# A change to a kernel

A Trainium2 kernel in raw Bass. Each change is traced through the code before it is run; then its result is given, and at the end why.

## The inputs

From the reference program:

~~~python
kernel_name = 'mk_seq_postln_d2_jaxref_r4_7ae0bc'
~~~

The reference program's inputs, by name, type and shape:

~~~text
L0_attn_x: float32 [2, 1024, 512]
L0_attn_cos: float32 [1024, 32]
L0_attn_sin: float32 [1024, 32]
L0_attn_Wq: float32 [512, 512]
L0_attn_Wk: float32 [512, 512]
L0_attn_Wv: float32 [512, 512]
L0_attn_Wo: float32 [512, 512]
L0_ffn_gate_up_packed: int32 [2816, 64]
L0_ffn_gate_up_scales: float16 [4, 2816]
L0_ffn_down_packed: int32 [512, 176]
L0_ffn_down_scales: float16 [11, 512]
L1_attn_Wq: float32 [32, 512]
L1_attn_Wk: float32 [32, 512]
L1_attn_Wog: float32 [512, 512]
L1_attn_Wig: float32 [512, 512]
L1_attn_Wo: float32 [512, 512]
L1_attn_g_norm_w: float32 [512]
L1_ffn_router_weight: float32 [512]
L1_ffn_router_bias: float32 [1]
L1_ffn_w1: float32 [512, 2048]
L1_ffn_b1: float32 [2048]
L1_ffn_w2: float32 [2048, 512]
L1_ffn_b2: float32 [512]
~~~

## The kernel

This version passes the check below. Parts that the changes do not touch are left out, as marked.

~~~python
from contextlib import ExitStack
import concourse.bass as bass
from concourse import mybir
F32 = mybir.dt.float32
F32R = mybir.dt.float32r
F16 = mybir.dt.float16
I32 = mybir.dt.int32
U16 = mybir.dt.uint16
ALU = mybir.AluOpType
ACT = mybir.ActivationFunctionType
AX = mybir.AxisListType
ds = bass.ds
P = 128
NB = 2
T = 1024
C = 512
KC = C // P
BLK = 512
TB = BLK // P
NBLK = NB * T // BLK
HEADS = 16
DH = C // HEADS
HG = P // DH
# ... lines 24 to 27 left out
DN_SLOTS = 8
SIGN_AND_MAGNITUDE = -0x72000000
FP16_UNBIAS = 16384.0
def three_products(pe, out, lh, ll, rh, rl, first, last):
    pe.matmul(out, lh, rh, start=first, stop=False)
    pe.matmul(out, ll, rh, start=False, stop=False)
    return pe.matmul(out, lh, rl, start=False, stop=last)
# ... lines 35 to 50 left out
class Constants:
    def __init__(self, nc, ctx):
        def sb(name, shape, dt=F32):
            return ctx.enter_context(nc.sbuf_tensor(name, shape, dt))
        self.ident = sb("ident", [P, P])
        self.ones = sb("ones", [P, P])
        self.before = sb("before", [P, P])
        self.head_mask = sb("head_mask", [P, P])
# ... lines 59 to 62 left out
        self.steps = ctx.enter_context(nc.semaphore("const_steps"))
        self.ready = ctx.enter_context(nc.semaphore("const_ready"))
    def make_ones(self, pool):
        pool.memset(self.ones[:, :], 1.0).then_inc(self.steps, 1)
        pool.wait_ge(self.steps, 1)
    def make(self, pool):
        k = 1
        def done(ins):
            nonlocal k
            k += 1
            ins.then_inc(self.steps, 1)
            pool.wait_ge(self.steps, k)
# ... lines 75 to 92 left out
        pool.affine_select(out=v, in_=v, compare_op=ALU.is_ge, fill=0.0, base=DH - 1,
                           pattern=[[DH, HG], [0, DH]], channel_multiplier=-1).then_inc(self.ready, 1)
class Carried:
    def __init__(self, nc, ctx):
# ... lines 97 to 99 left out
        ctx.enter_context(nc.sbuf_tensor("arena", [P, size // 4], F32))
        self.ps = ctx.enter_context(nc.psum_tensor("ps", [P, 8, 512], F32))
        put = self.put
        self.x = [put(f"x{n}", [P, TB, C], 8 * n) for n in range(NBLK)]
        self.xt_hi = [put(f"xt_hi{i}", [P, KC, BLK], 32 + 16 * i, F32R) for i in range(2)]
        self.xt_lo = [put(f"xt_lo{i}", [P, KC, BLK], 40 + 16 * i, F32R) for i in range(2)]
        self.xt_raw = [put(f"xt_raw{i}", [P, KC, BLK], 40 + 16 * i) for i in range(2)]
# ... lines 107 to 116 left out
    def put(self, name, shape, at, dt=F32):
        return self.nc.alloc_sbuf_tensor_at(name, shape, dt, offset=self.at + int(at * 1024))
def linear_attention(nc, x_in, xT, wT, gu_packed, gu_scales, dn_packed, dn_scales, dn_parts, carried, const):
    ctx, sems = ExitStack(), []
    with ctx:
        def sb(name, shape, dt=F32):
            return ctx.enter_context(nc.sbuf_tensor(name, shape, dt))
        def sem(name):
            sems.append(nc.alloc_semaphore(name))
            return sems[-1]
        put = carried.put
        x, xt_hi, xt_lo, xt_raw = carried.x, carried.xt_hi, carried.xt_lo, carried.xt_raw
        gu_val, dn_val, gu_scale, shift = carried.gu_val, carried.dn_val, carried.gu_scale, carried.shift
# ... lines 130 to 137 stand in the diff
        q_at = [[184, 96], [184, 116]]
        q_hi_at = [[20, 192], [108, 192]]
# ... lines 140 to 145 left out
        kv = [put(f"a_kv{b}", [P, KC, P], q_at[b][1]) for b in range(NB)]
        kvt_hi = [put(f"a_kvt_hi{b}", [P, KC, P], q_at[b][1] + 2, F32R) for b in range(NB)]
        kvt_lo = [put(f"a_kvt_lo{b}", [P, KC, P], q_at[b][1] + 4, F32R) for b in range(NB)]
        k_sum = [put(f"a_k_sum{b}", [P, KC, PAD + P // SEL], (28.25, 148)[b]) for b in range(NB)]
# ... lines 150 to 152 left out
                                                for i, name in enumerate(("all", "hi", "lo")))
        SLOTS_A = 6
# ... lines 155 to 162 stand in the diff
        st = [sb(f"a_st{i}", [P, 6]) for i in range(3)]
        mv = [sb(f"a_mv{i}", [P, 2]) for i in range(3)] + [carried.last_mv]
        off = [sb(f"a_off{i}", [P, 1]) for i in range(2)]
        filler = sb("a_filler", [P, 1])
# ... lines 167 to 177 stand in the diff
            return 2 if b == NB - 1 and t == NT - 2 else t % 2
# ... lines 179 to 185 stand in the diff
        s_xt = [sem(f"a_xt_loaded{n}") for n in range(NBLK)]
        s_xth = sem("a_xt_hi_done")
        s_xtl = sem("a_xt_lo_done")
        s_x2l = sem("a_third_xt_lo_done")
# ... lines 190 to 197 left out
        s_dss = sem("a_dn_scale_parts_stored")
        s_pk = [sem(f"a_packed_loaded{i}") for i in range(len(nib_at))]
# ... lines 200 to 221 stand in the diff
        s_mh = sem("a_merged_hi_done")
        s_ml = sem("a_merged_lo_done")
# ... lines 224 to 230 left out
        s_r = sem("a_residual_added")
# ... lines 232 to 241 left out
        NGU = 2 * IT
        NCHUNK = NGU + DN_SLOTS
        def nib_slot(n):
            return n % SLOTS_A if n < LATE_CHUNK else 4 + (n - LATE_CHUNK) % SLOTS_B
# ... lines 246 to 249 left out
        def _(sp):
            def packed(n):
                i = nib_slot(n)
                held = use_of_slot(n)[1]
                if held is not None:
                    sp.wait_ge(s_v, held + 1)
                elif n >= LATE_CHUNK:
                    sp.wait_ge(s_y, NT)
                if n < NGU:
                    for kk in range(KC):
                        sp.dma_start(nib[i][:, kk * P:(kk + 1) * P], gu_packed[:, kk, n * P:(n + 1) * P].unsqueeze(1)
                                     .to_broadcast([P // NIB, NIB, P])).then_inc(s_pk[i], 16)
                else:
# ... lines 263 to 268 stand in the diff
                first, last = TB * n + tiles[0], TB * n + tiles[-1] + 1
# ... lines 270 to 278 stand in the diff
            packed(2)
            sp.dma_start(w_raw[WQ][:, :, :], wT[WQ]).then_inc(s_w[0], 16)
            for n in range(3, 6):
                packed(n)
            sp.dma_start(w_raw[WO][:, :, :], wT[WO]).then_inc(s_w[1], 16)
# ... lines 284 to 291 stand in the diff
            packed(LATE_CHUNK)
            packed(LATE_CHUNK + 1)
            sp.wait_ge(s_v, LATE_CHUNK)
            rows_of(1, range(TB), s_xr[1])
            sp.wait_ge(s_q, KC)
# ... lines 297 to 306 stand in the diff
            rows_of(3, range(TB - 1, TB), s_xr3)
            sp.wait_ge(s_dss, 32)
            sp.wait_ge(s_xr3, 16)
        @block.scalar
        def _(act):
            def x_high(n):
# ... lines 313 to 315 left out
                act.activation(xt_hi[n % 2][:, :, :], xt_raw[n % 2][:, :, :], ACT.Copy).then_inc(s_xth, 1)
            def weight_high(i):
                act.wait_ge(s_w[i - WQ], 16)
                act.activation(w_hi[i][:, :, :], w_raw[i][:, :, :], ACT.Copy).then_inc(s_wh[i], 1)
            def values(n):
                act.wait_ge(s_n2, n + 1)
                if n >= LATE_CHUNK:
                    act.wait_ge(s_y, NT)
                out = gu_val[:, n, :, :].rearrange("p k o -> p (k o)") if n < NGU else dn_val[:, n - NGU, :]
# ... lines 325 to 355 stand in the diff
                act.wait_ge(s_m, KC * b + g + 1)
                act.activation(m_hi[b][g][:, :], ps[:, GROUP + g, :], ACT.Copy).then_inc(s_mh, 1)
            def query_high(b, h, g):
                act.wait_ge(s_qs, 2 * KC * b + KC * h + g + 1)
                act.activation(q_hi[b][h][:, g, :], q[b][h][:, g, :], ACT.Copy).then_inc(s_qh, 1)
            def normalise(b, t):
                i = NT * b + t
                r = x[2 * b + t // TB][:, t % TB, :]
                act.wait_ge(s_shf, i + 1)
                act.activation(r, r, ACT.Identity, bias=off[i % 2][:, :], scale=rstd[t % 2][:, :]).then_inc(s_out, 1)
# ... lines 366 to 378 stand in the diff
                for n in range(NT):
                    if b and n == 0:
# ... lines 381 to 387 stand in the diff
                        elif n == 1:
                            weight_high(WQ)
                        elif n == 3:
                            weight_high(WO)
                        elif n == 5:
                            act.wait_ge(s_gs, 16)
                            act.activation(gu_scale[:, :, :], gu_scale16[:, :, :], ACT.Copy).then_inc(s_gsc, 1)
                    elif n == 0:
# ... lines 396 to 413 stand in the diff
                if b:
# ... lines 415 to 417 left out
                query_exp(b, 1, 2)
# ... lines 419 to 421 left out
                query_exp(b, 1, 3)
# ... lines 423 to 426 left out
                for g in range(KC):
# ... lines 428 to 433 stand in the diff
            def done(ins):
# ... lines 435 to 438 left out
            def x_low(n):
                dve.wait_ge(s_xth, n)
                dve.tensor_tensor(xt_lo[n % 2][:, :, :], xt_raw[n % 2][:, :, :], xt_hi[n % 2][:, :, :].bitcast(F32),
                                  ALU.subtract).then_inc(s_xtl, 1)
            def weight_low(i):
                dve.wait_ge(s_wh[i], 1)
                dve.tensor_tensor(w_lo[i][:, :, :], w_raw[i][:, :, :], w_hi[i][:, :, :].bitcast(F32), ALU.subtract).then_inc(s_wl[i], 1)
# ... lines 446 to 451 left out
            def keys(b, n):
# ... lines 453 to 485 stand in the diff
            def inverse(b, h):
                dve.wait_ge(s_z, 2 * b + h + 1)
                dve.wait_ge(s_bc, 2 * b + h)
                done(dve.tensor_scalar(inv[b][:, :], ps[:, SMALL, 0:P], 1e-6, None, ALU.add))
                dve.reciprocal(inv[b][:, :], inv[b][:, :]).then_inc(s_zi, 1)
            def normalised(b, h, g):
                dve.wait_ge(s_bc, 2 * b + h + 1)
                dve.tensor_tensor(q[b][h][:, g, :], ps[:, GROUP + g, :], q[b][h][:, g, :], ALU.mult).then_inc(s_qs, 1)
            def query_low(b, h, g):
                dve.wait_ge(s_qh, 2 * KC * b + KC * h + g + 1)
                dve.tensor_tensor(q_lo[b][h][:, g, :], q[b][h][:, g, :], q_hi[b][h][:, g, :].bitcast(F32), ALU.subtract).then_inc(s_ql, 1)
            def rows_low(c):
                dve.wait_ge(s_fh, c + 1)
                dve.tensor_tensor(xt_lo[0][:, c, :], ps[:, ROWS_T, :], xt_hi[0][:, c, :].bitcast(F32), ALU.subtract).then_inc(s_fl, 1)
            def residual(b, t):
                i = NT * b + t
# ... lines 502 to 505 left out
                dve.tensor_tensor(r, ps[:, Y_BANK[b][t], :], r, ALU.add).then_inc(s_r, 1)
            def statistics(b, t):
                i = NT * b + t
                n, u = 2 * b + t // TB, t % TB
                dve.wait_ge(s_r, i + 1)
# ... lines 511 to 515 left out
                dve.tensor_scalar(var[t % 2][:, :], mv[mv_of(b, t)][:, 1:2], LN_EPS, None, ALU.add).then_inc(s_var, 1)
# ... lines 517 to 546 stand in the diff
                        elif n == 2:
                            weight_low(WQ)
                        elif n == 4:
                            weight_low(WO)
                        elif n == 6:
# ... lines 552 to 555 left out
                            dve.tensor_tensor(dn_scale_lo[:, :], dn_scale16[:, :], dn_scale_hi[:, :], ALU.subtract).then_inc(s_dsp, 1)
                    elif n == 1:
# ... lines 558 to 574 stand in the diff
                queries(b, 1, 1)
# ... lines 576 to 582 left out
                queries(b, 1, 2)
# ... lines 584 to 588 left out
                queries(b, 1, 3)
# ... lines 590 to 607 left out
            finish(1, 6)
# ... lines 609 to 617 stand in the diff
            for g in range(KC):
                pool.wait_ge(s_sel, g + 1)
                pool.affine_select(out=v, in_=v, compare_op=ALU.not_equal, fill=1.0, base=-g * P // KC,
                                   pattern=[[-SEL, TB], [-1, HG], [0, DH]], channel_multiplier=1).then_inc(s_sel, 1)
# ... lines 622 to 628 stand in the diff
                b, t = divmod(i, NT)
                scale = rstd[rstd_of(b, t)]
                pool.wait_ge(s_out, max(0, i - 1))
                pool.tensor_tensor(scale[:, :], var[i % 2][:, :], const.minus_half[:, 0:1], ALU.pow).then_inc(s_rstd, 1)
                if i < NB * NT - 2:
                    pool.wait_ge(s_rstd, i + 1)
                    pool.tensor_scalar(off[i % 2][:, :], mv[t % 3][:, 0:1], scale[:, :], -1.0, ALU.mult, ALU.mult).then_inc(s_shf, 1)
        @block.tensor
        def _(pe):
            def warm_up(count):
# ... lines 639 to 666 stand in the diff
                        pe.matmul(ps[:, k_bank(0, n), :], xt_hi[0][:, c, n * P:(n + 1) * P], w_hi[WK][:, c, :], start=c == 0, stop=False)
                    pe.wait_ge(s_x0l, c + 1)
                    for n in range(TB):
# ... lines 670 to 712 stand in the diff
                pe.wait_ge(s_ks, b + 1)
                pe.wait_ge(s_qr, 2 * KC * b + KC * (h + 1))
                if h == 0:
                    pe.wait_ge(s_kvl, b + 1)
                else:
                    pe.wait_ge(s_zi, 2 * b + 1)
                for t in range(TB):
                    for g in range(KC):
                        ins = pe.matmul(ps[g * DH:(g + 1) * DH, SMALL, 0:P], k_sum[b][:, g, PAD - SEL * t:PAD - SEL * t + DH],
                                        q[b][h][:, g, t * P:(t + 1) * P], start=(t == 0), stop=(t == TB - 1), skip_group_check=True)
                ins.then_inc(s_z, 1)
            def spread(b, h):
# ... lines 725 to 730 left out
                for t in range(TB):
                    for g in range(KC):
                        d = slice(g * DH, (g + 1) * DH)
                        ins = pe.matmul(ps[:, GROUP + g, t * P:(t + 1) * P], sel[d, t, :], inv[b][d, :], start=True, stop=True)
                ins.then_inc(s_bc, 1)
            def project_out(b, t):
# ... lines 737 to 743 left out
                elif t == 1 - b:
                    pe.wait_ge(s_qr, 2 * KC * b + KC + 3)
                elif t == 2:
                    pe.wait_ge(s_qr, 2 * KC * (b + 1))
                elif t == 3:
                    pe.wait_ge(s_zi, 2 * b + 2)
                else:
                    pe.wait_ge(s_r, NT * b + t - 3)
                for c in range(KC):
# ... lines 753 to 755 left out
                    ins = three_products(pe, ps[:, Y_BANK[b][t], :], q_hi[b][h][:, c, lhs], q_lo[b][h][:, c, lhs],
                                         m_hi[b][c][:, :], m_lo[b][c][:, :], c == 0, c == KC - 1)
                ins.then_inc(s_y, 1)
            def transpose_rows(c):
# ... lines 760 to 762 left out
                for t in range(TB):
                    ins = pe.transpose(ps[:, ROWS_T, t * P:(t + 1) * P], x[0][:, t, c * P:(c + 1) * P], const.ident[:, :])
                ins.then_inc(s_ft, 1)
            warm_up(WARM)
# ... lines 767 to 787 stand in the diff
                query(b, 1, 1)
# ... lines 789 to 791 left out
                query(b, 1, 2)
                if b:
                    transpose_rows(2)
                query(b, 1, 3)
# ... lines 796 to 801 left out
                for t in range(2, NT):
# ... lines 803 to 805 left out
class FinishRows:
    def __init__(self, nc, x, y, junk, const, sb, sem):
        self.x, self.y, self.junk, self.const = x, y, junk, const
# ... lines 809 to 820 left out
        self.s_r = sem("fresidual_added")
# ... lines 822 to 826 left out
    def take(self, act, b, t, y, s_dn):
        act.wait_ge(s_dn, IT * (b + 1))
        act.wait_ge(self.s_r, TB * b)
        act.activation(self.y[:, t, :], y, ACT.Copy).then_inc(self.s_ye, 1)
# ... lines 831 to 836 left out
    def mean_square(self, dve, b):
        dve.wait_ge(self.s_ss, TB * b + TB)
        dve.tensor_scalar(self.ms[:, :], self.ss[:, :], 1.0 / C, RMS_EPS, ALU.mult, ALU.add).then_inc(self.s_ms, 1)
    def inverse_rms(self, pool, b):
        pool.wait_ge(self.s_ms, b + 1)
        pool.tensor_tensor(self.rms[:, :], self.ms[:, :], self.const.minus_half[:, :], ALU.pow).then_inc(self.s_rms, 1)
    def residual(self, dve, b, t):
# ... lines 844 to 846 left out
        dve.scalar_tensor_tensor(out=x[:, t, :], in0=self.y[:, t, :], scalar=self.rms[:, t:t + 1], in1=x[:, t, :],
                                 op0=ALU.mult, op1=ALU.add).then_inc(self.s_r, 1)
    def statistics(self, dve, b, t):
        dve.wait_ge(self.s_r, TB * b + t + 1)
# ... lines 851 to 885 left out
def feed_forward_to_end(nc, carried, dn_packed, dn_parts, wqkT, wogT, wigT, woT, norm_w, router_w, router_b, x3, score,
# ... lines 887 to 889 left out
    with ctx:
        def sb(name, shape, dt=F32):
            return ctx.enter_context(nc.sbuf_tensor(name, shape, dt))
        def sem(name):
            sems.append(nc.alloc_semaphore(name))
            return sems[-1]
        WQK, WIG, WOG, WO = range(4)
        NW = 4
        REP = P // DK
        w_cols = [P, C, C, C]
        put = carried.put
        x, xt_hi, xt_lo = carried.x, carried.xt_hi, carried.xt_lo
# ... lines 902 to 917 left out
        w_raw = [put("gw_qk_raw", [P, KC, P], 192)] + [put("gw_raw", [P, KC, C], 64)] * 2 + [put("gwo_raw", [P, KC, C], 124)]
        w_hi = [put(f"gw_hi{i}", [P, KC, w_cols[i]], w_at[i][0], F32R) for i in range(NW)]
        w_lo = [put(f"gw_lo{i}", [P, KC, w_cols[i]], w_at[i][1], F32R) for i in range(NW)]
# ... lines 921 to 996 left out
        ps = carried.ps
# ... lines 998 to 1029 left out
        s_wh = sem("gw_hi_done")
        s_wl = sem("gw_lo_done")
# ... lines 1032 to 1034 left out
        s_xtl = sem("bxt_lo_done")
# ... lines 1036 to 1077 left out
        s_r = sem("gresidual_added")
# ... lines 1079 to 1258 left out
        def _(act):
# ... lines 1260 to 1265 left out
            def down_values(j):
# ... lines 1267 to 1269 left out
                act.activation(dn_val[:, j - DN_SLOTS, :], nib[j - DN_SLOTS][:, :].bitcast(F16)[:, 1:2 * C:2], ACT.Copy,
                               scale=FP16_UNBIAS).then_inc(s_dv, 1)
# ... lines 1272 to 1513 left out
        def _(dve):
# ... lines 1515 to 1619 left out
            def mask(n, t):
# ... lines 1621 to 2109 left out
        def _(pe):
# ... lines 2111 to 2242 left out
            def outputs(n, t):
# ... lines 2244 to 2255 left out
                for chunks_of_o in ((0, 1), (2, 3)) if n == 0 else (range(KC),):
                    for j in chunks_of_o:
                        bank, cols = out_at(n, j)
                        ins = pe.matmul(ps[:, bank, cols], x[n][:, t, j * P:(j + 1) * P], at[t % 2][:, :], start=True, stop=first)
                    if not first:
                        if n == 0 and 2 in chunks_of_o:
                            pe.wait_ge(s_two, t)
                        for j in chunks_of_o:
                            bank, cols = out_at(n, j)
# ... lines 2265 to 2505 left out
def transformer_two_layers(nc, x, xT, wqT, wkT, wvT, woT, gu_packed, gu_scales, dn_packed, dn_scales,
# ... lines 2507 to 2514 left out
    with ExitStack() as ctx:
        const = Constants(nc, ctx)
# ... lines 2517 to 2554 left out
    for name, value in laid_out.items():
# ... lines 2556 to 2561 left out
~~~

## The check

Each version is built for the chip and then run in the instruction-level simulator with its race detector on. The run must end, and the outputs must be finite and agree with the reference within bounds. A version can fail by a data race, a semaphore race, a deadlock, NaN or inf, wrong values, a read of memory that it has not written, or a refusal by the build. The simulator fills memory that was never written with NaN and refuses most reads of bytes that still belong to an earlier tile.

## Change 1, to the kernel above

~~~diff
--- before.py
+++ after.py
@@ -130,8 +130,8 @@
         WK, WV, WQ, WO = range(4)
         NT = T // P
         at_of_w = [(108, 116), (124, 132), (140, 160), (168, 176)]
-        w_hi = [put(f"a_w_hi{i}", [P, KC, C], at_of_w[i][0], F32R) for i in range(4)]
-        w_lo = [put(f"a_w_lo{i}", [P, KC, C], at_of_w[i][1], F32R) for i in range(4)]
+        w_hi = [None if i == WV else put(f"a_w_hi{i}", [P, KC, C], at_of_w[i][0], F32R) for i in range(4)]
+        w_lo = [None if i == WV else put(f"a_w_lo{i}", [P, KC, C], at_of_w[i][1], F32R) for i in range(4)]
         w_raw = [put(f"a_w_raw{i}", [P, KC, C], at_of_w[i][1]) for i in range(4)]
         SEL = 4
         PAD = 3 * SEL
@@ -155,8 +155,16 @@
         SLOTS_B, LATE_CHUNK = 6, 16
         nib_at = [8, 10, 12, 14, 16, 18, 192, 194, 196, 198]
         nib = [put(f"a_nib{i}", [P, C], at_, I32) for i, at_ in enumerate(nib_at)]
-        k = [put(f"a_k{i}", [P, C], 20 + 2 * i) for i in range(2)]
-        v1 = [put(f"a_v1_{i}", [P, HEADS, DH + 1], 24 + i * 66 / 32) for i in range(2)]
+        KB = 3
+        k_at = [(20, 24), (22, 26), (184, 186)]
+        k = [put(f"a_k{i}", [P, C], k_at[i][0]) for i in range(KB)]
+        k_lo = [put(f"a_k_lo{i}", [P, C], k_at[i][0], F32R) for i in range(KB)]
+        k_hi = [put(f"a_k_hi{i}", [P, C], k_at[i][1], F32R) for i in range(KB)]
+        k_acc = put("a_k_acc", [P, C], 190)
+        xr = [put(f"a_xr{i}", [P, C], 124 + 2 * i) for i in range(2)]
+        xr_lo = [put(f"a_xr_lo{i}", [P, C], 124 + 2 * i, F32R) for i in range(2)]
+        xr_hi = [put(f"a_xr_hi{i}", [P, C], 128 + 2 * i, F32R) for i in range(2)]
+        xk = put("a_xk", [P, KC, C], 124)
         gu_scale16 = put("a_gu_scale16", [P, 2 * IT, KC], 29, F16)
         e = put("a_e", [P, C], 30)
         lane = sb("a_lane", [P, 1], I32)
@@ -167,11 +175,12 @@
         var = [sb(f"a_var{i}", [P, 1]) for i in range(2)]
         rstd = [sb(f"a_rstd{i}", [P, 1]) for i in range(2)] + [carried.last_rstd]
         ps = carried.ps
-        KV, SMALL, PROJ, GROUP, ROWS_T = 0, 1, 4, 4, 0
-        Q_BANK = (2, 3, 2, 3)
+        SUMS, SMALL, PROJ, GROUP, ROWS_T = 0, 1, 4, 4, 0
         Y_BANK = ((0, 2, 3, 1, 0, 2, 3, 1), (2, 0, 3, 1, 2, 0, 3, 1))
         def k_bank(b, n):
-            return (PROJ, PROJ + 2, Q_BANK[0], Q_BANK[1])[n] if b == 0 and n < TB else PROJ + 2 * (n % 2)
+            return PROJ + n % TB
+        def q_bank(h, m):
+            return 2 + m % 2 if h else (4, 5, 6, 3)[m]
         def mv_of(b, t):
             return 3 if b == NB - 1 and t == NT - 2 else t % 3
         def rstd_of(b, t):
@@ -179,7 +188,11 @@
         s_x0 = [sem(f"a_first_xt_loaded{c}") for c in range(KC)]
         s_x0h = sem("a_first_xt_hi_done")
         s_x0l = sem("a_first_xt_lo_done")
-        s_kvw = [[sem(f"a_{name}_loaded{c}") for c in range(KC)] for name in ("wk", "wv")]
+        s_wk = [sem(f"a_wk_loaded{c}") for c in range(KC)]
+        s_wv = sem("a_wv_loaded")
+        s_xrl = [sem(f"a_row_tile_loaded{i}") for i in range(2)]
+        s_xrh = sem("a_row_tile_hi_done")
+        s_xrlo = sem("a_row_tile_lo_done")
         s_w = [sem(f"a_{name}_loaded") for name in ("wq", "wo")]
         s_wh = [sem(f"a_w_hi_done{i}") for i in range(4)]
         s_wl = [sem(f"a_w_lo_done{i}") for i in range(4)]
@@ -200,22 +213,25 @@
         s_n1 = sem("a_nibble_shifted")
         s_n2 = sem("a_nibble_masked")
         s_v = sem("a_values_done")
-        s_k0 = sem("a_first_k_projected")
-        s_proj = sem("a_k_v_projected")
+        s_proj = sem("a_k_projected")
         s_ek = sem("a_k_exp_done")
         s_k = sem("a_k_ready")
-        s_vr = sem("a_v_ready")
-        s_ones = sem("a_ones_ready")
-        s_kvt = sem("a_kv_tile_added")
+        s_kh = sem("a_k_hi_done")
+        s_kl = sem("a_k_lo_done")
+        s_ka = sem("a_k_accumulated")
+        s_xk = sem("a_xk_tile_added")
+        s_xka = sem("a_xk_taken_by_act")
+        s_xkd = sem("a_xk_taken_by_dve")
+        s_kst = sem("a_k_totalled")
         s_q = sem("a_q_projected")
         s_er = sem("a_q_negative_part")
         s_eq = sem("a_q_exp_done")
         s_qr = sem("a_q_ready")
         s_zero = sem("a_k_sum_zeroed")
         s_sel = sem("a_selection_step")
-        s_kvb = sem("a_kv_blocks_ready")
+        s_kvb = sem("a_kv_masked")
         s_ks = sem("a_k_sums_ready")
-        s_kvtp = sem("a_kv_transposed")
+        s_kvtp = sem("a_kv_formed")
         s_kvh = sem("a_kv_hi_done")
         s_kvl = sem("a_kv_lo_done")
         s_m = sem("a_weights_merged")
@@ -263,6 +279,12 @@
                     j = n - NGU
                     sp.dma_start(nib[i][:, :], dn_packed[j * (P // NIB):(j + 1) * (P // NIB), :].unsqueeze(1)
                                  .to_broadcast([P // NIB, NIB, C])).then_inc(s_pk[i], 16)
+            def row_tile(i):
+                if i % NT >= 2:
+                    sp.wait_ge(s_xk, i - 1)
+                elif i >= NT:
+                    sp.wait_ge(s_kvtp, 1)
+                sp.dma_start(xr[i % 2][:, :], x_in[i, :, :]).then_inc(s_xrl[i % 2], 16)
             def block_of_xt(n):
                 sp.dma_start(xt_raw[n % 2][:, :, :], xT[:, :, n * BLK:(n + 1) * BLK]).then_inc(s_xt[n], 16)
             def rows_of(n, tiles, s):
@@ -270,9 +292,9 @@
                 sp.dma_start(x[n][:, tiles[0]:tiles[-1] + 1, :], x_in[first:last, :, :].rearrange("t p c -> p t c")).then_inc(s, 16)
             for c in range(KC):
                 sp.dma_start(xt_raw[0][:, c, :], xT[:, c, 0:BLK]).then_inc(s_x0[c], 16)
-                sp.dma_start(w_raw[WK][:, c, :], wT[WK][:, c, :]).then_inc(s_kvw[WK][c], 16)
-            for c in range(KC):
-                sp.dma_start(w_raw[WV][:, c, :], wT[WV][:, c, :]).then_inc(s_kvw[WV][c], 16)
+                sp.dma_start(w_raw[WK][:, c, :], wT[WK][:, c, :]).then_inc(s_wk[c], 16)
+            row_tile(0)
+            row_tile(1)
             packed(0)
             packed(1)
             block_of_xt(1)
@@ -284,8 +306,17 @@
             sp.dma_start(gu_scale16[:, :, :], gu_scales).then_inc(s_gs, 16)
             sp.dma_start(dn_scale16[:, :], dn_scales).then_inc(s_ds, 16)
             rows_of(0, range(TB), s_xr[0])
-            for n in range(6, LATE_CHUNK):
+            sp.dma_start(w_raw[WV][:, :, :], wT[WV]).then_inc(s_wv, 16)
+            for n in range(6, 11):
                 packed(n)
+            row_tile(2)
+            for n in range(11, 14):
+                packed(n)
+            row_tile(3)
+            for n in range(14, LATE_CHUNK):
+                packed(n)
+            for i in range(4, NT):
+                row_tile(i)
             sp.wait_ge(s_dsp, 2)
             sp.dma_start(dn_parts[0], dn_scale_hi[:, :]).then_inc(s_dss, 16)
             sp.dma_start(dn_parts[1], dn_scale_lo[:, :]).then_inc(s_dss, 16)
@@ -297,10 +328,19 @@
             block_of_xt(2)
             sp.wait_ge(s_q, 2 * KC)
             block_of_xt(3)
-            for n in range(LATE_CHUNK + 2, NCHUNK):
+            row_tile(NT)
+            row_tile(NT + 1)
+            for n in range(LATE_CHUNK + 2, NCHUNK - 3):
                 packed(n)
+            row_tile(NT + 2)
+            for n in range(NCHUNK - 3, NCHUNK - 1):
+                packed(n)
+            row_tile(NT + 3)
+            packed(NCHUNK - 1)
+            for i in range(NT + 4, 2 * NT):
+                row_tile(i)
             sp.wait_ge(s_v, NCHUNK)
-            sp.wait_ge(s_kvt, NT * NB)
+            sp.wait_ge(s_xk, NT * NB)
             rows_of(2, range(TB), s_xr[2])
             rows_of(3, range(TB - 1), s_xr[3])
             sp.wait_ge(s_qr, 4 * KC)
@@ -325,31 +365,34 @@
                 act.activation(out, nib[nib_slot(n)][:, :].bitcast(F16)[:, 1:2 * C:2], ACT.Copy, scale=FP16_UNBIAS).then_inc(s_v, 1)
             def key_exp(b, n):
                 i = NT * b + n
-                if i < TB:
-                    act.wait_ge(s_k0, i + 1)
-                else:
-                    act.wait_ge(s_proj, i + 1)
+                act.wait_ge(s_proj, i + 1)
                 act.wait_ge(s_k, i)
                 act.wait_ge(s_qr, 2 * KC * b)
                 act.activation(e[:, :], ps[:, k_bank(b, n), :], ACT.Exp).then_inc(s_ek, 1)
-            def value(b, n):
-                i = NT * b + n
-                act.wait_ge(s_proj, i + 1)
-                act.wait_ge(s_kvt, max(0, i - 1))
-                act.wait_ge(s_ones, 2 * b + 2)
-                act.activation(v1[n % 2][:, :, 0:DH], ps[:, PROJ + 2 * (n % 2) + 1, :].rearrange("p (h e) -> p h e", h=HEADS),
-                               ACT.Copy).then_inc(s_vr, 1)
+            def key_high(b, n):
+                act.wait_ge(s_k, NT * b + n + 1)
+                act.activation(k_hi[n % KB][:, :], k[n % KB][:, :], ACT.Copy).then_inc(s_kh, 1)
+            def row_tile_high(i):
+                act.wait_ge(s_xrl[i % 2], 16 * (i // 2 + 1))
+                act.wait_ge(s_xk, max(0, i - 1))
+                if i == NT:
+                    act.wait_ge(s_kvtp, 1)
+                act.activation(xr_hi[i % 2][:, :], xr[i % 2][:, :], ACT.Copy).then_inc(s_xrh, 1)
+            def take_xk(b):
+                act.wait_ge(s_xk, NT * (b + 1))
+                for c in range(2):
+                    act.activation(xk[:, c, :], ps[:, c, :], ACT.Copy).then_inc(s_xka, 1)
             def query_exp(b, h, m):
                 i = 2 * KC * b + KC * h + m
                 act.wait_ge(s_q, i + 1)
                 act.wait_ge(s_qr, i)
                 act.wait_ge(s_k, NT * (b + 1))
-                act.activation(e[:, :], ps[:, Q_BANK[m], :], ACT.Relu, scale=-1.0).then_inc(s_er, 1)
+                act.activation(e[:, :], ps[:, q_bank(h, m), :], ACT.Relu, scale=-1.0).then_inc(s_er, 1)
                 act.wait_ge(s_er, i + 1)
                 act.activation(e[:, :], e[:, :], ACT.Exp, scale=-1.0).then_inc(s_eq, 1)
             def kv_high(b):
-                act.wait_ge(s_kvtp, b + 1)
-                act.activation(kvt_hi[b][:, :, :], ps[:, SMALL, :].rearrange("p (g n) -> p g n", g=KC), ACT.Copy).then_inc(s_kvh, 1)
+                act.wait_ge(s_kvb, b + 1)
+                act.activation(kvt_hi[b][:, :, :], kv[b][:, :, :], ACT.Copy).then_inc(s_kvh, 1)
             def merged_high(b, g):
                 if b == 0:
                     act.wait_ge(s_dss, 32)
@@ -366,13 +409,13 @@
             def rows_high(c):
                 act.wait_ge(s_ft, c + 1)
                 act.activation(xt_hi[0][:, c, :], ps[:, ROWS_T, :], ACT.Copy).then_inc(s_fh, 1)
-            for i in (WK, WV):
-                for c in range(KC):
-                    if i == WK:
-                        act.wait_ge(s_x0[c], 16)
-                        act.activation(xt_hi[0][:, c, :], xt_raw[0][:, c, :], ACT.Copy).then_inc(s_x0h, 1)
-                    act.wait_ge(s_kvw[i][c], 16)
-                    act.activation(w_hi[i][:, c, :], w_raw[i][:, c, :], ACT.Copy).then_inc(s_wh[i], 1)
+            for c in range(KC):
+                act.wait_ge(s_x0[c], 16)
+                act.activation(xt_hi[0][:, c, :], xt_raw[0][:, c, :], ACT.Copy).then_inc(s_x0h, 1)
+                act.wait_ge(s_wk[c], 16)
+                act.activation(w_hi[WK][:, c, :], w_raw[WK][:, c, :], ACT.Copy).then_inc(s_wh[WK], 1)
+            row_tile_high(0)
+            row_tile_high(1)
             unpacked = ({1: (0, 1), 2: (2,), 3: (3, 4), 4: (5, 6, 7), 5: (8, 9), 6: (10, 11, 12), 7: (13, 14, 15)},
                         {1: (16,), 2: (17, 18), 3: (19, 20), 4: (21, 22), 5: (23, 24), 6: (25, 26), 7: (27, 28)})
             for b in range(NB):
@@ -381,7 +424,7 @@
                         normalise(0, NT - 2)
                         normalise(0, NT - 1)
                     key_exp(b, n)
-                    value(b, n)
+                    key_high(b, n)
                     if b == 0:
                         if n == 0:
                             x_high(1)
@@ -396,18 +439,22 @@
                         x_high(3)
                     for i in unpacked[b].get(n, ()):
                         values(i)
+                    if n >= 3:
+                        row_tile_high(NT * b + n - 1)
+                row_tile_high(NT * b + NT - 1)
                 query_exp(b, 0, 0)
                 if b:
                     values(NCHUNK - 1)
                 query_exp(b, 0, 1)
+                take_xk(b)
+                query_exp(b, 0, 2)
                 kv_high(b)
-                query_exp(b, 0, 2)
+                query_exp(b, 0, 3)
                 merged_high(b, 0)
                 merged_high(b, 1)
-                query_exp(b, 0, 3)
+                query_exp(b, 1, 0)
                 merged_high(b, 2)
                 merged_high(b, 3)
-                query_exp(b, 1, 0)
                 if b:
                     rows_high(0)
                 query_exp(b, 1, 1)
@@ -428,6 +475,9 @@
                     query_high(b, 1, g)
                 for t in range(NT - 2):
                     normalise(b, t)
+                if b == 0:
+                    row_tile_high(NT)
+                    row_tile_high(NT + 1)
         @block.vector
         def _(dve):
             step = 0
@@ -453,33 +503,42 @@
                 i = NT * b + n
                 dve.wait_ge(s_ek, i + 1)
                 done(dve.tensor_scalar(e[:, :], e[:, :], 1.0, None, ALU.min))
-                dve.wait_ge(s_kvt, max(0, i - 1))
-                if b:
+                if n >= KB:
+                    dve.wait_ge(s_xk, i - KB + 1)
+                elif b:
                     dve.wait_ge(s_y, TB)
-                dve.scalar_tensor_tensor(out=k[n % 2][:, :], in0=ps[:, k_bank(b, n), :], scalar=0.0, in1=e[:, :],
+                dve.scalar_tensor_tensor(out=k[n % KB][:, :], in0=ps[:, k_bank(b, n), :], scalar=0.0, in1=e[:, :],
                                          op0=ALU.max, op1=ALU.add).then_inc(s_k, 1)
+            def key_low(b, n):
+                i = NT * b + n
+                dve.wait_ge(s_kh, i + 1)
+                dve.wait_ge(s_ka, i + 1)
+                dve.tensor_tensor(k_lo[n % KB][:, :], k[n % KB][:, :], k_hi[n % KB][:, :].bitcast(F32), ALU.subtract).then_inc(s_kl, 1)
+            def take_xk(b):
+                dve.wait_ge(s_xk, NT * (b + 1))
+                for c in range(2, KC):
+                    dve.tensor_copy(xk[:, c, :], ps[:, c, :]).then_inc(s_xkd, 1)
             def queries(b, h, m):
                 i = 2 * KC * b + KC * h + m
                 dve.wait_ge(s_eq, i + 1)
                 if h:
                     dve.wait_ge(s_m, KC * (b + 1))
-                dve.scalar_tensor_tensor(out=q[b][h][:, m, :], in0=ps[:, Q_BANK[m], :], scalar=0.0, in1=e[:, :],
+                dve.scalar_tensor_tensor(out=q[b][h][:, m, :], in0=ps[:, q_bank(h, m), :], scalar=0.0, in1=e[:, :],
                                          op0=ALU.max, op1=ALU.add).then_inc(s_qr, 1)
             def kv_blocks(b):
-                sums = ps[:, KV, 0:KC * (DH + 1)].rearrange("p (g e) -> p g e", g=KC)
+                dve.wait_ge(const.ready, 1)
+                dve.wait_ge(s_kvtp, b + 1)
+                dve.tensor_tensor(kv[b][:, :, :], ps[:, SMALL, :].rearrange("p (g n) -> p g n", g=KC),
+                                  const.head_mask[:, :].unsqueeze(1).to_broadcast([P, KC, P]), ALU.mult).then_inc(s_kvb, 1)
+            def key_sums(b):
                 mask = const.head_mask[:, :].rearrange("p (h e) -> p h e", e=DH)
-                dve.wait_ge(const.ready, 1)
                 dve.wait_ge(s_zero, b + 1)
-                dve.wait_ge(s_kvt, NT * (b + 1))
-                dve.tensor_tensor(kv[b][:, :, :].rearrange("p g (h e) -> p g h e", e=DH),
-                                  sums[:, :, 0:DH].unsqueeze(2).to_broadcast([P, KC, HG, DH]),
-                                  mask.unsqueeze(1).to_broadcast([P, KC, HG, DH]), ALU.mult).then_inc(s_kvb, 1)
-                dve.tensor_tensor(k_sum[b][:, :, PAD:PAD + SEL], sums[:, :, DH:DH + 1].to_broadcast([P, KC, HG]),
+                dve.wait_ge(s_kst, b + 1)
+                dve.tensor_tensor(k_sum[b][:, :, PAD:PAD + SEL], ps[:, SUMS, 0:KC].unsqueeze(2).to_broadcast([P, KC, HG]),
                                   mask[:, :, 0].unsqueeze(1).to_broadcast([P, KC, HG]), ALU.mult).then_inc(s_ks, 1)
             def kv_low(b):
                 dve.wait_ge(s_kvh, b + 1)
-                dve.tensor_tensor(kvt_lo[b][:, :, :], ps[:, SMALL, :].rearrange("p (g n) -> p g n", g=KC),
-                                  kvt_hi[b][:, :, :].bitcast(F32), ALU.subtract).then_inc(s_kvl, 1)
+                dve.tensor_tensor(kvt_lo[b][:, :, :], kv[b][:, :, :], kvt_hi[b][:, :, :].bitcast(F32), ALU.subtract).then_inc(s_kvl, 1)
             def merged_low(b, g):
                 dve.wait_ge(s_mh, KC * b + g + 1)
                 dve.tensor_tensor(m_lo[b][g][:, :], ps[:, GROUP + g, :], m_hi[b][g][:, :].bitcast(F32), ALU.subtract).then_inc(s_ml, 1)
@@ -517,30 +576,26 @@
             def finish(b, t):
                 residual(b, t)
                 statistics(b, t)
-            for i in range(2):
-                dve.memset(v1[i][:, :, DH:DH + 1], 1.0).then_inc(s_ones, 1)
             dve.wait_ge(s_ln, 1)
             dve.tensor_scalar(lane[:, :], lane[:, :], NIB - 1, 2, ALU.bitwise_and, ALU.logical_shift_left).then_inc(s_shift, 1)
             dve.wait_ge(s_shift, 1)
             dve.tensor_scalar(shift[:, :], lane[:, :], -1.0, 28.0, ALU.mult, ALU.add).then_inc(s_shift, 1)
             dve.wait_ge(s_shift, 2)
-            for i in (WK, WV):
-                for c in range(KC):
-                    if i == WK:
-                        dve.wait_ge(s_x0h, c + 1)
-                        dve.tensor_tensor(xt_lo[0][:, c, :], xt_raw[0][:, c, :], xt_hi[0][:, c, :].bitcast(F32), ALU.subtract).then_inc(s_x0l, 1)
-                    dve.wait_ge(s_wh[i], c + 1)
-                    dve.tensor_tensor(w_lo[i][:, c, :], w_raw[i][:, c, :], w_hi[i][:, c, :].bitcast(F32), ALU.subtract).then_inc(s_wl[i], 1)
+            for c in range(KC):
+                dve.wait_ge(s_x0h, c + 1)
+                dve.tensor_tensor(xt_lo[0][:, c, :], xt_raw[0][:, c, :], xt_hi[0][:, c, :].bitcast(F32), ALU.subtract).then_inc(s_x0l, 1)
+                dve.wait_ge(s_wh[WK], c + 1)
+                dve.tensor_tensor(w_lo[WK][:, c, :], w_raw[WK][:, c, :], w_hi[WK][:, c, :].bitcast(F32), ALU.subtract).then_inc(s_wl[WK], 1)
             masked = ({0: (0, 1), 1: (2,), 2: (3, 4), 3: (5, 6, 7), 4: (8, 9), 5: (10, 11, 12), 6: (13, 14, 15)},
                       {0: (16,), 1: (17, 18), 2: (19, 20), 3: (21, 22), 4: (23, 24), 5: (25, 26), 6: (27, 28), 7: (29,)})
             for b in range(NB):
                 for n in range(NT):
                     if b and n == 0:
-                        for i in range(2):
-                            dve.memset(v1[i][:, :, DH:DH + 1], 1.0).then_inc(s_ones, 1)
                         finish(0, NT - 2)
                         finish(0, NT - 1)
                     keys(b, n)
+                    if n:
+                        key_low(b, n - 1)
                     if b == 0:
                         if n == 1:
                             x_low(1)
@@ -558,17 +613,20 @@
                         x_low(3)
                     for i in masked[b].get(n, ()):
                         nibbles(i)
-                kv_blocks(b)
+                key_low(b, NT - 1)
                 queries(b, 0, 0)
                 queries(b, 0, 1)
+                take_xk(b)
+                queries(b, 0, 2)
+                kv_blocks(b)
+                key_sums(b)
                 kv_low(b)
-                queries(b, 0, 2)
+                queries(b, 0, 3)
                 merged_low(b, 0)
                 merged_low(b, 1)
-                queries(b, 0, 3)
+                queries(b, 1, 0)
                 merged_low(b, 2)
                 merged_low(b, 3)
-                queries(b, 1, 0)
                 inverse(b, 0)
                 if b:
                     rows_low(0)
@@ -609,9 +667,29 @@
         @block.gpsimd
         def _(pool):
             pool.iota(lane[:, :], pattern=[[0, 1]], base=0, channel_multiplier=1).then_inc(s_ln, 1)
+            def row_tile_low(i):
+                pool.wait_ge(s_xrh, i + 1)
+                pool.tensor_tensor(xr_lo[i % 2][:, :], xr[i % 2][:, :], xr_hi[i % 2][:, :].bitcast(F32), ALU.subtract).then_inc(s_xrlo, 1)
+            def accumulate_keys(b, n):
+                i = NT * b + n
+                pool.wait_ge(s_k, i + 1)
+                if n:
+                    pool.wait_ge(s_ka, i)
+                    pool.tensor_tensor(k_acc[:, :], k_acc[:, :], k[n % KB][:, :], ALU.add).then_inc(s_ka, 1)
+                else:
+                    pool.tensor_copy(k_acc[:, :], k[0][:, :]).then_inc(s_ka, 1)
+            def keys_and_row_tiles(b):
+                for n in range(KB):
+                    accumulate_keys(b, n)
+                for n in range(KB, NT):
+                    accumulate_keys(b, n)
+                    row_tile_low(NT * b + n - 1)
+                row_tile_low(NT * b + NT - 1)
             const.make_ones(pool)
-            pool.wait_ge(s_xtl, 1)
+            row_tile_low(0)
+            row_tile_low(1)
             const.make(pool)
+            keys_and_row_tiles(0)
             pool.memset(k_sum[0][:, :, :], 0.0).then_inc(s_zero, 1)
             pool.memset(sel[:, :, :], 0.0).then_inc(s_sel, 1)
             v = sel[:, :, :].rearrange("p c (h e) -> p c h e", e=DH)
@@ -622,7 +700,11 @@
             pool.wait_ge(s_xth, 2)
             pool.tensor_tensor(xt_lo[0][:, :, :], xt_raw[0][:, :, :], xt_hi[0][:, :, :].bitcast(F32), ALU.subtract).then_inc(s_x2l, 1)
             for i in range(NB * NT - 1):
-                if i == NT:
+                if i == NT - 2:
+                    row_tile_low(NT)
+                    row_tile_low(NT + 1)
+                elif i == NT:
+                    keys_and_row_tiles(1)
                     pool.wait_ge(s_y, NT)
                     pool.memset(k_sum[1][:, :, :], 0.0).then_inc(s_zero, 1)
                 pool.wait_ge(s_var, i + 1)
@@ -639,28 +721,21 @@
                 pe.wait_ge(const.steps, 1)
                 for _ in range(count):
                     pe.matmul(ps[:, 3, 0:P], const.ones[:, :], const.ones[:, :], start=True, stop=True)
-            def tile_kv(b, n, weights=(WK, WV)):
+            def tile_k(b, n):
                 i = NT * b + n
                 h, t = n // TB, n % TB
-                bank = PROJ + 2 * (n % 2)
-                if n < 2:
+                if n < TB:
                     pe.wait_ge(s_qs, 2 * KC * b)
+                    pe.wait_ge(s_x2l, 1)
                 else:
-                    pe.wait_ge(s_k, i - 1)
-                    pe.wait_ge(s_vr, i - 1)
-                if b and h == 0:
-                    pe.wait_ge(s_x2l, 1)
-                elif h:
-                    pe.wait_ge(s_xtl, b + h)
-                for w in weights:
-                    for c in range(KC):
-                        if i == 0:
-                            pe.wait_ge(s_wl[w], c + 1)
-                        ins = three_products(pe, ps[:, bank + w, :], xt_hi[h][:, c, t * P:(t + 1) * P], xt_lo[h][:, c, t * P:(t + 1) * P],
-                                             w_hi[w][:, c, :], w_lo[w][:, c, :], c == 0, c == KC - 1)
+                    pe.wait_ge(s_k, i - TB + 1)
+                    pe.wait_ge(s_xtl, b + 1)
+                for c in range(KC):
+                    ins = three_products(pe, ps[:, k_bank(b, n), :], xt_hi[h][:, c, t * P:(t + 1) * P], xt_lo[h][:, c, t * P:(t + 1) * P],
+                                         w_hi[WK][:, c, :], w_lo[WK][:, c, :], c == 0, c == KC - 1)
                 ins.then_inc(s_proj, 1)
             def first_keys():
-                for c in range(KC):
+                for c in range(KC - 1):
                     pe.wait_ge(s_x0h, c + 1)
                     pe.wait_ge(s_wh[WK], c + 1)
                     for n in range(TB):
@@ -670,43 +745,61 @@
                         pe.matmul(ps[:, k_bank(0, n), :], xt_lo[0][:, c, n * P:(n + 1) * P], w_hi[WK][:, c, :], start=False, stop=False)
                     pe.wait_ge(s_wl[WK], c + 1)
                     for n in range(TB):
-                        ins = pe.matmul(ps[:, k_bank(0, n), :], xt_hi[0][:, c, n * P:(n + 1) * P], w_lo[WK][:, c, :], start=False, stop=c == KC - 1)
-                        if c == KC - 1:
-                            ins.then_inc(s_k0, 1)
-            def add_kv(b, n):
+                        pe.matmul(ps[:, k_bank(0, n), :], xt_hi[0][:, c, n * P:(n + 1) * P], w_lo[WK][:, c, :], start=False, stop=False)
+                c = KC - 1
+                pe.wait_ge(s_x0l, KC)
+                pe.wait_ge(s_wl[WK], KC)
+                for n in range(TB):
+                    three_products(pe, ps[:, k_bank(0, n), :], xt_hi[0][:, c, n * P:(n + 1) * P], xt_lo[0][:, c, n * P:(n + 1) * P],
+                                   w_hi[WK][:, c, :], w_lo[WK][:, c, :], False, True).then_inc(s_proj, 1)
+            def add_xk(b, n):
                 i = NT * b + n
-                pe.wait_ge(s_k, i + 1)
-                pe.wait_ge(s_vr, i + 1)
-                if n == 0 and b:
-                    pe.wait_ge(s_r, NT * b - 2)
-                for g in range(KC):
-                    for j in range(HG):
-                        h = HG * g + j
-                        ins = pe.matmul(ps[j * DH:(j + 1) * DH, KV, g * (DH + 1):(g + 1) * (DH + 1)], k[n % 2][:, h * DH:(h + 1) * DH],
-                                        v1[n % 2][:, h, :], start=(n == 0 and g == 0), stop=(n == NT - 1), skip_group_check=True)
-                ins.then_inc(s_kvt, 1)
+                pe.wait_ge(s_xrh, i + 1)
+                pe.wait_ge(s_kh, i + 1)
+                if n == 0:
+                    pe.wait_ge(s_r, NT * b)
+                for c in range(KC):
+                    pe.matmul(ps[:, c, :], xr_hi[n % 2][:, c * P:(c + 1) * P], k_hi[n % KB][:, :], start=n == 0, stop=False)
+                pe.wait_ge(s_xrlo, i + 1)
+                for c in range(KC):
+                    pe.matmul(ps[:, c, :], xr_lo[n % 2][:, c * P:(c + 1) * P], k_hi[n % KB][:, :], start=False, stop=False)
+                pe.wait_ge(s_kl, i + 1)
+                for c in range(KC):
+                    ins = pe.matmul(ps[:, c, :], xr_hi[n % 2][:, c * P:(c + 1) * P], k_lo[n % KB][:, :], start=False, stop=n == NT - 1)
+                ins.then_inc(s_xk, 1)
             def query(b, h, m):
                 i = 2 * KC * b + KC * h + m
                 pe.wait_ge(s_wl[WQ], 1)
-                if h == 0 and m < 2:
-                    pe.wait_ge(s_r, NT * b)
+                if h == 0 and m < 3:
+                    pe.wait_ge(s_k, NT * b + 5 + m)
+                elif h == 0:
+                    pe.wait_ge(s_xkd, 2 * (b + 1))
                 else:
                     pe.wait_ge(s_qr, i - 1)
                 for c in range(KC):
-                    ins = three_products(pe, ps[:, Q_BANK[m], :], w_hi[WQ][:, c, m * P:(m + 1) * P], w_lo[WQ][:, c, m * P:(m + 1) * P],
+                    ins = three_products(pe, ps[:, q_bank(h, m), :], w_hi[WQ][:, c, m * P:(m + 1) * P], w_lo[WQ][:, c, m * P:(m + 1) * P],
                                          xt_hi[h][:, c, :], xt_lo[h][:, c, :], c == 0, c == KC - 1)
                 ins.then_inc(s_q, 1)
-            def transpose_kv(b):
-                pe.wait_ge(s_kvb, b + 1)
-                pe.wait_ge(s_r, NT * b)
+            def form_kv(b):
+                pe.wait_ge(s_wv, 16)
+                pe.wait_ge(s_xka, 2 * (b + 1))
+                pe.wait_ge(s_xkd, 2 * (b + 1))
                 for g in range(KC):
-                    ins = pe.transpose(ps[:, SMALL, g * P:(g + 1) * P], kv[b][:, g, :], const.ident[:, :])
+                    for c in range(KC):
+                        ins = pe.matmul(ps[:, SMALL, g * P:(g + 1) * P], w_raw[WV][:, c, g * P:(g + 1) * P], xk[:, c, g * P:(g + 1) * P],
+                                        start=c == 0, stop=c == KC - 1)
                 ins.then_inc(s_kvtp, 1)
+            def total_keys(b):
+                pe.wait_ge(const.steps, 1)
+                pe.wait_ge(s_ka, NT * (b + 1))
+                for g in range(KC):
+                    ins = pe.matmul(ps[:, SUMS, g:g + 1], k_acc[:, g * P:(g + 1) * P], const.ones[:, 0:1], start=True, stop=True)
+                ins.then_inc(s_kst, 1)
             def merge(b, g):
                 pe.wait_ge(s_wl[WO], 1)
                 pe.wait_ge(s_kvl, b + 1)
                 pe.wait_ge(s_k, NT * (b + 1))
-                pe.wait_ge(s_vr, NT * (b + 1))
+                pe.wait_ge(s_qr, 2 * KC * b + min(g + 1, 3))
                 three_products(pe, ps[:, GROUP + g, :], kvt_hi[b][:, g, :], kvt_lo[b][:, g, :], w_hi[WO][:, g, :], w_lo[WO][:, g, :],
                                True, True).then_inc(s_m, 1)
             def normalisers(b, h):
@@ -767,21 +860,27 @@
             for b in range(NB):
                 if b == 0:
                     first_keys()
-                for n in range(NT):
-                    tile_kv(b, n, (WV,) if b == 0 and n < TB else (WK, WV))
-                    if n:
-                        add_kv(b, n - 1)
+                else:
+                    for n in range(TB):
+                        tile_k(b, n)
+                for n in range(TB, NT):
+                    add_xk(b, n - TB)
+                    tile_k(b, n)
+                add_xk(b, NT - 4)
+                add_xk(b, NT - 3)
                 query(b, 0, 0)
-                add_kv(b, NT - 1)
+                add_xk(b, NT - 2)
                 query(b, 0, 1)
-                transpose_kv(b)
+                add_xk(b, NT - 1)
                 query(b, 0, 2)
+                form_kv(b)
+                total_keys(b)
+                query(b, 0, 3)
                 merge(b, 0)
                 merge(b, 1)
-                query(b, 0, 3)
+                query(b, 1, 0)
                 merge(b, 2)
                 merge(b, 3)
-                query(b, 1, 0)
                 normalisers(b, 0)
                 if b:
                     transpose_rows(0)
~~~

### Trace

1. Hunks in order.
 - `w_hi`/`w_lo` for WV become None.
 - `k`, `v1` give way to `k`/`k_lo`/`k_hi` (three slots), `k_acc`, `xr`, `xr_lo`, `xr_hi` and `xk`.
 - Banks: `k_bank` = 4+n%4, new `q_bank`, SUMS=0.
 - Semaphores: `s_wk`, `s_wv`, `s_xrl`, `s_xrh`, `s_xrlo`, `s_kh`, `s_kl`, `s_ka`, `s_xk`, `s_xka`, `s_xkd`, `s_kst`.
 - SP gains `row_tile`, interleaved with `packed`.
 - ACT gains `key_high`, `row_tile_high`, `take_xk`. DVE gains `key_low`, `take_xk`, `key_sums`. Pool gains `row_tile_low`, `accumulate_keys`.
 - PE has `tile_k`, `add_xk`, `form_kv`, `total_keys`, and a new query/merge order.

2. Is the algebra kept? `add_xk` gives ps[c] = x_chunk^T k, 128x512, one bank each. `form_kv` computes w_raw[WV]^T xk, so rows are value dims and columns are key dims. That is the layout the old transpose delivered, and `merge` uses it as stationary over value dims. The mask now comes after, elementwise. Sums: k_acc^T times ones gives [P,1] per g. SUMS columns 0:4 broadcast to HG=4, equal to SEL. The values agree.

3. Accumulation bits. `add_xk` starts each bank at n == 0 only, one group per bank. `form_kv` runs its four g groups one after another in bank 1. A later start clears bits, not data, as the Trainium skill says on PSUM, and each g is finished by then. `total_keys` uses single matmuls. No partial sum is lost.

4. Memory at 124..140. xr is 124..128, xr_hi 128..132, xk 124..132, raw WV 132..140. `take_xk` waits `s_xk` 8(b+1), behind PE's reads. Those waited on `s_xrlo` and `s_xrh`, so Pool and ACT reads are done. Refill of tiles 8 and 9 waits `s_kvtp` 1, after xk was read. `row_tile_high(8)` waits for it too. Tile 10 waits `s_xk` 9, so tile 8 was consumed. `s_xrl[0]` for i=8 waits 80 = five DMAs. Each next DMA on that semaphore is issued only after the earlier tile was used, so the count is unambiguous.

5. Key slots. k is at 20, 22, 184, k_hi at 24, 26, 186, k_acc at 190. q[b][0] covers 184..192. `queries(0,0,0)` writes 184..186, used last by tile 5. It follows `s_q` 1, and PE issued that query after `add_xk(0,5)`. The TensorE page states that matmuls complete in program order. m=3 writes 190..192 after `s_q` 4, and query 3 follows `total_keys`. In batch 1, k and k_acc wait through `s_y` 4, when projections 0..3 have read q[0][0] and q_hi at 20..28. Reuse at n>=3 waits `s_xk` i-2. Pool's reading of k is covered because `key_low` waits `s_ka`. x[2] and x[3] load over 16..32 after `s_xk` 16. All these reuses are ordered.

6. Banks. Key tiles 4..7 wait `s_k` i-3, hence the previous tile in that bank was read. Query banks 4, 5, 6 wait `s_k` 5, 6, 7, whose tiles n=4, 5, 6 sit there. Query 3 uses bank 3 after `s_xkd`. Query(1,0) goes to bank 2 after that same wait. Query(1,1) in bank 3 waits `s_qr` 4. Merge banks 4..6 wait `s_qr` 1..3, and bank 7 waits `s_k` 8. `form_kv` into bank 1 and `total_keys` into bank 0 follow both takes. `normalisers` waits `s_ks`, issued by DVE after `kv_blocks`. In batch 1 `add_xk` waits `s_r` 8 for the Y banks, and `tile_k` waits `s_qs` 8 for banks 4..7. No collision is open.

7. Deadlock in batch 0? `row_tile_high(2)` at ACT n=3 needs SP past `packed(10)`, which wants `s_v` 5. `values(3)`, `values(4)` stand before it. Tile 2 also needs `s_xk` 1: this takes xrh 1, kh 1, xrlo 1 and kl 1, the last after `keys(0,1)`. At n=4, `packed(13)` wants `s_v` 8 and `values(7)` stands before. At n=5, `packed(15)` wants `s_v` 10, given by `values(9)`. `keys(0,7)` wants `s_xk` 5. `add_xk(4)` follows `tile_k(7)`, which needs `s_k` 4 and `s_xtl` 1, and kl 5 comes at DVE n=5. Tile 7 wants `s_xk` 6 with kl 6 from DVE n=6. The cycle never closes.

8. Tail of batch 0. PE: query 0, add 6, query 1, add 7, query 2, form, total, query 3. DVE: queries 0 and 1, take, queries 2, blocks, sums, low, queries 3. ACT: exp 1, take, exp 2, `kv_high`, exp 3. `queries(b,1,0)` wants `s_m` 4. Merges 2 and 3 follow query(1,0) on PE and need no `merged_low`. `s_zero` comes after `row_tile_low(7)`, whose ACT part precedes the queries. It drains.

9. Batch boundary. Pool at i=6 does `row_tile_low(8)`, needing ACT's high after `normalise(0,5)`. That needs `s_shf` 6, from i=5. SP issues tiles 8 and 9 before `packed(18)`, which waits `s_y` 8. Pool then serves i=6 and 7 once DVE's `finish(0,6)` and `finish(0,7)` run, so ACT's normalise calls pass. At i=8 `keys_and_row_tiles(1)` begins. `s_xtl` for tiles 4..7 of batch 1 is 2, from `x_low(1)` and `x_low(3)`.

10. Batch 1 with NCHUNK=30 (`values(NCHUNK - 1)` follows 28). Tile 10 stands behind `packed(26)`, slot 8, held by 20, so `s_v` 21. ACT n=3 runs `values(20)` just before `row_tile_high(10)`: exactly 21. Tile 11 is behind `packed(28)`, `s_v` 23, given by `values(22)` at n=4. Tile 12 is behind `packed(29)`, `s_v` 24, given by `values(24)` at n=5. DVE `nibbles(26)` at n=5 needs only `s_v` 21. `nibbles(29)` at n=7 needs `s_xk` 10, met.

11. Legality and space. Pool touches SBUF only. Each DVE operation has at most one PSUM input. F32R operands are written under F32R names. `form_kv` is F32 with F32, and `s_wv` guards its weights. The placements of m_hi, the sel tiles and dn_scale16 lie in left-out lines. Nothing printed shows an overlap with 184..192, which q already occupied. Removing Pool's `s_xtl` wait frees no printed buffer, since the constants have their own tensors. The repeated `const.steps` 1 wait is a threshold reached once.

12. The riskiest access is the SP interleave at tile 10. It is closed by `values(20)` standing ahead of `row_tile_high(10)`. Next is k_acc under q, closed by `total_keys` before query 3. No fault was found, and left-out lines keep some doubt. The forecast is a pass.

Verdict before the run: it passes the check (chance of passing: 85 in 100).

### Result

The version passed the check.

## Why change 1 passed

A near version failed with a data race:

~~~text
RaceCondition: Single-core race (core 0)
WRITE(a_xr_hi0_137) without proper synchronization with prior op READ(a_xr_hi0_137) which is PE instruction #107, but this WRITE is only synchronized with PE instructions through #70.
Prior Instruction I-1733 :  PE Matmult wait:S[a_k_hi_done]>=3 out=[dt.float32@ps_set:[[4096, 128], [1, 512]]] in=[dt.float32r@a_k_hi2_131_set:[[512, 128], [1, 512]], dt.float32r@a_xr_hi0_137_set:[[512, 128], [1, 128]]] start_tensor_calc=False stop_tensor_calc=False tile_size=(128, 128) tile_position=(0, 0) 
[cut]
~~~

From that version to this one:

~~~diff
--- before.py
+++ after.py
@@ -689,6 +689,6 @@
             row_tile_low(0)
             row_tile_low(1)
+            const.make(pool)
             keys_and_row_tiles(0)
-            const.make(pool)
             pool.memset(k_sum[0][:, :, :], 0.0).then_inc(s_zero, 1)
             pool.memset(sel[:, :, :], 0.0).then_inc(s_sel, 1)
@@ -755,4 +755,5 @@
             def add_xk(b, n):
                 i = NT * b + n
+                pe.wait_ge(s_xrh, i + 1)
                 pe.wait_ge(s_kh, i + 1)
                 if n == 0:
~~~

In `add_xk`, the first four matmuls read `xr_hi[n % 2]`, and `pe.wait_ge(s_xrh, i + 1)` makes them wait until ACT has filled it. The easiest place to break is tile 2. On ACT, `key_high(b, n)` for n = 2 runs one trip before `row_tile_high(NT * b + n - 1)` for tile 2, which is called at n = 3. `s_kh` can therefore reach 3 while `xr_hi[0]` still holds tile 0.

The near version lacked that wait. Its message names a PE read of `a_xr_hi0_137` with `a_k_hi2_131`, gated by `S[a_k_hi_done]>=3`, which is a hi-by-hi matmul of `add_xk(0, 2)`. The unordered write is likely `row_tile_high(2)`, since `act.wait_ge(s_xk, max(0, i - 1))` orders it only behind `add_xk(0, 0)`. The following `pe.wait_ge(s_xrlo, i + 1)` implies the hi copy is done, but it stands after those reads.

With the added wait, fill and read are ordered. In the other direction, `s_xk` >= i - 1 covers the reads of tile i - 2. That each buffer needs both orders follows from the code and the message. The pair also moves `const.make(pool)`, which neither orders nor touches the ACT write and PE read that the message names.

On a chip. No chip run of this version is shown, and a pass in the simulator leaves that open.

The trace in hindsight. The forecast was right, but its reasons cover the real risk only in part. Step 4 names `s_xrh` only to show that ACT has finished reading the raw row tiles before `xk` is written over them. No step asks whether `s_kh` alone would admit the `xr_hi` read, and step 12 ranks the SP interleave as riskiest.

Step 10 is false in "`s_v` 24, given by `values(24)`": `packed(29)` uses slot 5, held by chunk 23, so the 24th increment comes from `values(23)`, also at n = 5. The absence of a deadlock there stands.

The pass settles the doubts on slot reuse, banks and progress for the simulator. Step 11 rested on left-out placements.

To carry over. When a change double-buffers a hi/lo split, check that the consumer's first read waits for the hi copy's own semaphore, or for one that implies the hi copy is done, such as the lo copy's; another operand's semaphore or a later lo wait does not cover it if the producer engine makes that other operand first.
